# A change to a kernel

A Trainium2 kernel in raw Bass. Each change is traced through the code before it is run; then its result is given, and at the end why.

## The inputs

From the reference program:

~~~python
kernel_name = 'mk_gnn_preln_d4_gnn_r16_1c521f'
~~~

The reference program's inputs, by name, type and shape:

~~~text
x: float32 [3125, 256]
src: int32 [103125]
dst: int32 [103125]
edge_attr_18: float32 [103125, 18]
edge_attr_64: float32 [103125, 64]
edge_type_8: int32 [103125]
edge_weight: float32 [103125]
L0_gnn_Wqkv: float32 [256, 512]
L0_gnn_bqkv: float32 [512]
L0_gnn_Wk_rpe: float32 [18, 128]
L0_gnn_bk_rpe: float32 [128]
L0_gnn_Wq_rpe: float32 [18, 128]
L0_gnn_bq_rpe: float32 [128]
L1_gnn_Wq: float32 [256, 256]
L1_gnn_bq: float32 [256]
L1_gnn_Wk: float32 [256, 256]
L1_gnn_bk: float32 [256]
L1_gnn_Wv: float32 [256, 256]
L1_gnn_bv: float32 [256]
L1_gnn_We: float32 [64, 32]
L1_gnn_be: float32 [32]
L1_gnn_Wo: float32 [256, 256]
L1_gnn_bo: float32 [256]
L1_gnn_ln1_g: float32 [256]
L1_gnn_ln1_b: float32 [256]
L1_gnn_ln2_g: float32 [256]
L1_gnn_ln2_b: float32 [256]
L1_gnn_W1: float32 [256, 1024]
L1_gnn_b1: float32 [1024]
L1_gnn_W2: float32 [1024, 256]
L1_gnn_b2: float32 [256]
L1_gnn_alpha: float32 [1]
L1_gnn_beta: float32 [1]
L2_gnn_weight: float32 [8, 256, 256]
L2_gnn_gamma: float32 [256]
L2_gnn_beta: float32 [256]
L3_gnn_W: float32 [256, 256]
L3_gnn_attn_l: float32 [4, 64]
L3_gnn_attn_r: float32 [4, 64]
L3_gnn_bias: float32 [256]
~~~

## The kernel

This version passes the check below. Parts that the changes do not touch are left out, as marked.

~~~python
from contextlib import ExitStack, contextmanager
import concourse.bass as bass
from concourse import mybir
F32 = mybir.dt.float32
BF16 = mybir.dt.bfloat16
I32 = mybir.dt.int32
ALU = mybir.AluOpType
ACT = mybir.ActivationFunctionType
AX_X = mybir.AxisListType.X
P = 128
N, DIM, E = 3125, 256, 103125
BN = P - 2
NB = -(-N // BN)
NR = NB * BN
LAST = N - (NB - 1) * BN
G = 8
DUOS = G // 2
TI = 808
ISTEPS = TI // G
DUO = 2 * P
# ... lines 21 to 27 stand in the diff
TB = -(-T // P)
TLAST = T - (TB - 1) * P
MAIN = 800
REST = E - MAIN * P
RCOL, RLAST = REST // P, REST % P
BIG = 1e30
DEN_EPS = 1e-16
GROUP = 5
# ... lines 36 to 42 left out
        self.label, self.attrs, self.width, self.words = label, attrs, width, words
# ... lines 44 to 55 left out
            def sbuf(name, shape, dt=F32):
                return ctx.enter_context(nc.sbuf_tensor(f"{label}_{name}", shape, dt))
            @staticmethod
            def sem(name):
                s = nc.alloc_semaphore(f"{label}_{name}")
                sems.append(s)
                return s
# ... lines 63 to 68 left out
def bc(ap, n):
    return ap.unsqueeze(len(ap.shape)).to_broadcast([*ap.shape, n])
# ... lines 71 to 118 left out
def sort_all(nc, C, A, x, by_src, by_dst, projected, kv0, q0):
    ps = C.psum
    ROUND = 4
    ROUNDS = ISTEPS // ROUND
    IOTA, SPARE, TABLE = 7, 1, 6
    PAIRS_OF_ROUNDS = ISTEPS // (2 * ROUND)
    LAST_ROUND = ISTEPS - PAIRS_OF_ROUNDS * 2 * ROUND
    H = projected.shape[1]
    FA = A["edge_attr_64"].shape[1]
    HALF = G // 2
    KV = kv0.shape[1]
    QW = q0.shape[2]
    QSCALE = 8 ** -0.5
    def at(j, b):
        return lambda k, o: j * (ROUND * k) + (b * k + o)
    def turn_of(j, b):
        return j * (ROUND // 2) + b // 2
    def opening(j, b, n):
        return isinstance(j, int) and j * ROUND + b < n
# ... lines 138 to 146 left out
    def rows_main(dram):
        return dram[0:MAIN * P, :].rearrange("(p j) a -> p j a", j=MAIN)
    def rows_rest(dram):
        return dram[MAIN * P:MAIN * P + RCOL * P, :].rearrange("(g p) a -> p g a", p=P)
    with phase(nc, "sort") as ph:
        src_i, dst_i, type_i = (ph.sbuf(name, [P, TI], I32) for name in ("src_i", "dst_i", "type_i"))
        weight = ph.sbuf("weight", [P, TI])
# ... lines 154 to 157 left out
        for K in keys_of:
# ... lines 159 to 181 left out
        earlier = ph.sbuf("earlier", [P, 2, P], BF16)
# ... lines 183 to 308 left out
        with ph.block() as block:
# ... lines 310 to 406 left out
            def _(act):
                def stage(j, b):
                    u = b % 2
                    act.wait_ge(feat_made, at(j, b)(1, 1))
                    act.wait_ge(feat_stored[u], turn_of(j, b) * 16)
                    act.copy(feat_out[:, u], ps[:, 2 + u, 0:HALF * 2 * H].rearrange("p (c w) -> p c w", c=G)).then_inc(feat_staged, 1)
                def take(j, b):
                    act.wait_ge(feat_turned, at(j, b)(1, 1))
                    act.copy(feat_t[:, b % 2], ps[:, 4 + b % 2, :].rearrange("p (i e) -> p i e", i=HALF)).then_inc(feat_taken, 1)
                take(0, 0)
                def body(j, b, ahead, tail):
# ... lines 418 to 421 left out
                    if not tail:
                        act.dma_start(rows_main(projected)[:, bass.ds(at(j, b)(G, 0), G), :], feat_out[:, b % 2]).then_inc(feat_stored[b % 2], 16)
                steps(act, body)
                act.dma_start(rows_rest(projected), feat_out[:, 0, 0:RCOL, :]).then_inc(feat_stored[0], 16)
                act.dma_start(projected[E - RLAST:E, :], feat_out[0:RLAST, 0, RCOL, :]).then_inc(feat_stored[0], 16)
                act.wait_ge(feat_stored[0], (ISTEPS // 2 + 2) * 16)
                act.wait_ge(feat_stored[1], ISTEPS // 2 * 16)
        def scatter(K, attr_dram, words, beside):
            O, A_, rec = K.order, K.order.attrs, K.rec
            reci = rec[:].bitcast(I32)
            name = O.label
# ... lines 433 to 439 stand in the diff
            ranked = ph.sem(f"{name}_ranked")
            table_ready = ph.sem(f"{name}_table_ready")
# ... lines 442 to 444 left out
            pos_ready = ph.sem(f"{name}_pos_ready")
# ... lines 446 to 461 stand in the diff
                @block.gpsimd
                def _(pool):
# ... lines 464 to 470 stand in the diff
                            for c in (2 * d, 2 * d + 1):
                                pool.indirect_dma_start(O.rec, bass.IndirectOffsetOnAxis(ap=pos_i[:, b, c:c + 1], axis=0),
                                                        rec[:, b, c, :], None).then_inc(scattered[b], 16)
                    steps(pool, body)
                    for b in range(ROUND):
                        pool.wait_ge(scattered[b], (ROUNDS + (b == 0)) * P)
                @block.scalar
                def _(act):
                    act.copy(table[0:NB, 0, :], starts[:]).then_inc(table_ready, 1)
                    beside.scalar_start(act)
                    def keys(j, b):
# ... lines 482 to 484 left out
                        act.copy(halves[:, u, :, 1], K.lo_b[:, cols]).then_inc(seg_ready, 1)
# ... lines 486 to 489 left out
                    def record_words(j, b):
                        cols = bass.ds(at(j, b)(G, 0), G)
                        act.wait_ge(scattered[b], j * P)
                        act.sem_inc(words_begun, 1)
# ... lines 494 to 500 left out
                    def body(j, b, ahead, tail):
                        n = at(j, b)
                        for d in range(PAIRS):
                            act.wait_ge(table_moved, n(PAIRS, d + 1))
                            act.wait_ge(looked_up, n(G, 2 * d))
                            act.copy(table[0:NB, (d + 1) % 2, :], ps[0:NB, TABLE, 0:P]).then_inc(table_ready, 1)
                            if ahead and d == 0:
                                if not opening(j, b, 1):
                                    act.wait_ge(pos_ready, n(PAIRS, 0))
# ... lines 510 to 518 left out
                def _(dve):
# ... lines 520 to 530 left out
                    def body(j, b, ahead, tail):
                        n, u = at(j, b), b % 2
                        for h in range(2):
                            dve.wait_ge(keys_ready, n(2, h + 1))
                            for c in range(4 * h, 4 * h + 4):
                                first, mates = (0, P) if c % 2 else (1, 0)
# ... lines 537 to 677 left out
        class SecondPass:
# ... lines 679 to 746 left out
            def scalar(act, j, b, d, tail):
# ... lines 748 to 756 left out
                if b == 2 and d == 1:
                    act.wait_ge(cur_turned, j + 1)
                    act.copy(cur_t[:], ps[:, SPARE, 0:2 * P].rearrange("p (k e) -> p k e", k=2)).then_inc(cur_copied, 1)
# ... lines 760 to 762 left out
        scatter(keys_of[1], projected, [("seg", keys_of[1].seg, False), ("lo", keys_of[1].lo_b, False), ("idx", src_i, True),
                                        ("rel", rel_i, True), ("weight", weight, False)], SecondPass)
        head_in = [ph.sem(f"head_in{i}") for i in range(2)]
        cont_step = ph.sem("cont_step")
        cont_rows = ph.sem("cont_rows")
        with ph.block() as block:
            @block.sync
            def _(sp):
                with nc.allow_non_contiguous_dma(reason="one word per tile"):
# ... lines 772 to 787 stand in the diff
                for i, K in enumerate(keys_of):
                    dve.wait_ge(cont_rows, i + 1)
                    dve.tensor_copy(K.order.cont_all[:, 0:512], ps[:, 2 * i, :])
                    dve.tensor_copy(K.order.cont_all[:, 512:TB * P], ps[:, 2 * i + 1, 0:TB * P - 512])
            @block.tensor
            def _(pe):
                for i, K in enumerate(keys_of):
                    pe.wait_ge(cont_step, 2 * i + 2)
                    for k in range(TB):
                        last = pe.matmul(ps[:, 2 * i + k // 4, P * (k % 4):P * (k % 4) + P],
                                         K.order.cont_key[:, k:k + 1].to_broadcast([P, P]), C.ident[:], start=True, stop=True)
# ... lines 799 to 804 left out
    C = Consts()
    C.psum = ctx.enter_context(nc.psum_tensor("banks", [P, 8, 512], F32))
    C.ident, C.ident_b = sb("ident", [P, P]), sb("ident_b", [P, P], BF16)
    C.lower, C.upper = sb("lower", [P, P]), sb("upper", [P, P])
    C.ones, C.to_next = sb("ones", [P, P]), sb("to_next", [P, P])
    C.zeros_b = sb("zeros_b", [P, P], BF16)
    C.iota, C.iota_i, C.iota_b = sb("iota", [P, P]), sb("iota_i", [P, P], I32), sb("iota_b", [P, P], BF16)
    C.columns, C.minus_p = sb("columns", [P, 2, P]), sb("minus_p", [P, 1])
    C.far_blank = sb("far_blank", [P, DIM + 2 * MOST_HEADS])
    C.far_blanked = nc.alloc_semaphore("far_blanked")
    return C
def make_order(nc, ctx, label, attrs, width, **words):
    def sb(name, shape, dt=F32):
        return ctx.enter_context(nc.sbuf_tensor(f"{label}_{name}", shape, dt))
    O = Order(label, attrs, width, **words)
    O.rec = nc.dram_tensor(f"{label}_records", (EP, width), F32, kind="Internal").ap()
    O.has_edges = sb("has_edges", [P, NB])
    O.duo_block = sb("duo_block", [1, STEPS], I32)
    O.cont_key, O.cont_all = sb("cont_key", [P, TB]), sb("cont_all", [P, TB * P])
    O.blank = sb("blank", [P, G, width])
    O.blanked = nc.alloc_semaphore(f"{label}_blanked")
# ... lines 826 to 829 left out
def edge_layer(nc, C, L, label, tab, q, acc, weights):
    kind, H, O, koff = L.kind, L.heads, L.order, L.koff
    MW, OW, ps = L.msg_width, L.out_width, C.psum
    word0 = 0 if kind < 3 else O.attrs
    RW = O.width - word0
    seg, lo, idx = (O.words[w] - word0 for w in ("seg", "lo", "idx"))
    HG = G * H
    dh = DIM // H
    QW = L.q_width
    DU = PAIRS if kind < 3 else 1
    HOT = F32 if kind < 3 else BF16
    BANKS = (1, 2, 5)
# ... lines 842 to 847 stand in the diff
    def at(j, b):
        return lambda k, o: j * (UNROLL * k) + (b * k + o)
    def size(j):
        return FINAL if isinstance(j, int) and j == ROUNDS - 1 else UNROLL
    def first_steps(j, b, n):
        return isinstance(j, int) and j * UNROLL + b < n
    def before(j, b, lag):
        if b >= lag:
            return j, b - lag
        return None if isinstance(j, int) and j == 0 else (j - 1, UNROLL + b - lag)
# ... lines 858 to 861 left out
    def turn_of(j, b):
        return j * (UNROLL // BUFS) + b // BUFS
    def steps(eng, body):
        for j in repeated(eng, ROUNDS - 1):
            for b in range(UNROLL):
                body(j, b)
        for b in range(FINAL):
            body(ROUNDS - 1, b)
    def drained(body):
        for b in range(FINAL, FINAL + 3):
            body(ROUNDS - 1, b)
    def lagging(j, b, lag):
        if b < size(j):
# ... lines 875 to 881 stand in the diff
        hot_t = ph.sbuf("hot_t", [P, 2, G, P], HOT)
        apart = ph.sbuf("apart", [P, G, P], BF16)
        off = ph.sbuf("off", [P, G, P], BF16)
        lo_b = ph.sbuf("lo_b", [P, G], BF16)
        tied = ph.sbuf("tied", [P, G])
        column = ph.sbuf("column", [P, 2, G])
        seg_wide = ph.sbuf("seg_wide", [P, G, H])
# ... lines 889 to 896 left out
        pair_sums = ph.sbuf("pair_sums", [P, PAIRS, OW])
        if kind == 0:
            K = G // 2 * O.width
            w_attr = ph.sbuf("w_attr", [K, G // 2, 2 * QW])
            attr_t = ph.sbuf("attr_t", [K, 2, 2, P])
        if kind == 3:
            q_left = ph.sbuf("q_left", [P, NB, H])
            q_parts = ph.sbuf("q_parts", [P, NB, 3, H], BF16)
# ... lines 905 to 911 stand in the diff
        lo_rows = ph.sem("lo_rows")
        lo_apart = ph.sem("lo_apart")
# ... lines 914 to 918 left out
        score_done = ph.sem("score_done")
# ... lines 920 to 926 left out
        placed = ph.sem("placed")
# ... lines 928 to 930 left out
        summed = ph.sem("summed")
        sums_copied = ph.sem("sums_copied")
        ends_out = ph.sem("ends_out")
        added = ph.sem("added")
# ... lines 935 to 940 left out
        with ph.block() as block:
            @block.sync
            def _(sp):
                if kind == 0:
                    sp.wait_ge(cleared, 1)
                    for c in range(G // 2):
                        for i, (w, bias) in enumerate(weights):
                            r0 = c * O.width
                            cols = slice(i * QW, i * QW + QW)
                            sp.dma_start(w_attr[r0:r0 + O.attrs, c, cols], w).then_inc(weights_in, 16)
                            r0 += O.words["one"]
# ... lines 952 to 960 stand in the diff
                if kind == 0:
# ... lines 962 to 974 stand in the diff
            def _(pe):
# ... lines 976 to 979 left out
                def spread_lo(j, b, h):
                    n = at(j, b)
                    if h == 0:
                        pe.wait_ge(cols_ready, n(1, 1))
# ... lines 984 to 991 left out
                def front(j, b):
# ... lines 993 to 997 left out
                    if not first_steps(j, b, 3):
# ... lines 999 to 1001 left out
                            pe.wait_ge(tail_copied, n(1, 1) - 3)
# ... lines 1003 to 1009 stand in the diff
                    n = at(j, b)
                    blocks = blocks_of(pe, O, j, b, UNROLL)
                    if kind == 3:
                        pe.wait_ge(hot_t_ready, n(2, 2))
                        pe.wait_ge(edges_used, n(1, 0))
                        for c in range(G):
                            last = pe.matmul(ps[:, 1, 3 * H * c:3 * H * c + 3 * H], hot_t[:, b % 2, c, :],
                                             q_parts[:, bass.ds(blocks[c // 2], 1)].rearrange("p o i h -> p (o i h)"), start=True, stop=True)
                        last.then_inc(at_edges, 1)
                        return
                    for m in pairs:
                        bank = BANKS[(PAIRS * b + m) % 3]
                        out = ps[:, bank, :].rearrange("p (c w) -> p c w", c=2)
                        rows = q[:, bass.ds(blocks[m], 1), :].rearrange("p o w -> p (o w)")
                        if not (isinstance(j, int) and j == 0 and PAIRS * b + m < 3):
                            pe.wait_ge(edges_used, n(PAIRS, m) - 2)
# ... lines 1026 to 1035 left out
                def turn_scores(j, b):
                    n = at(j, b)
                    pe.wait_ge(score_done, n(1, 1))
# ... lines 1039 to 1043 left out
                    pe.sem_inc(turns_begun, 1)
                    pe.transpose(ps[0:HG, 4, P:2 * P], score[:].rearrange("p g h -> p (g h)"), C.ident[:]).then_inc(score_turned, 1)
                def turn_back(j, b):
# ... lines 1047 to 1054 left out
                    pe.sem_inc(turns_begun, 1)
# ... lines 1056 to 1082 left out
                def body(j, b):
                    inside = b < size(j)
                    older, oldest = lagging(j, b, 1), lagging(j, b, 2)
                    ahead, beyond = (after(j, b, 1), after(j, b, 2)) if inside else (None, None)
# ... lines 1087 to 1114 left out
                def body_by_heads(j, b):
                    inside = b < size(j)
                    older, oldest = lagging(j, b, 1), lagging(j, b, 2)
                    ahead, beyond = (after(j, b, 1), after(j, b, 2)) if inside else (None, None)
# ... lines 1119 to 1135 left out
                drained(body)
            @block.scalar
# ... lines 1138 to 1147 stand in the diff
                                   bias=C.minus_p[:]).then_inc(lo_apart, 1)
                def hot_rows(j, b, h):
                    n = at(j, b)
                    if not first_steps(j, b, 2):
# ... lines 1152 to 1166 left out
                def one_hot(j, b, between=None):
                    n = at(j, b)
                    act.wait_ge(placed, n(2, 2))
                    for c in range(G):
                        last = act.activation(off[:, c, :], C.columns[:, c % 2, :], ACT.Abs, bias=column[:, b % 2, c:c + 1], scale=-1.0)
                    last.then_inc(off_ready, 1)
                    if between:
                        move_sums(*between, (2,))
                    if not first_steps(j, b, 2):
                        act.wait_ge(summed, n(PAIRS, 0) - PAIRS)
                    act.wait_ge(off_ready, n(1, 1))
                    act.activation(hot[:, b % 2], off[:], ACT.Relu, bias=1.0, scale=-1.0).then_inc(hot_ready, 1)
# ... lines 1179 to 1185 left out
                def move_sums(j, b, pairs):
# ... lines 1187 to 1190 left out
                    for m in pairs:
                        act.wait_ge(summed, n(PAIRS, m + 1))
# ... lines 1193 to 1211 left out
                def body(j, b):
                    inside = b < size(j)
                    older, oldest = lagging(j, b, 1), lagging(j, b, 2)
                    ahead, beyond = (after(j, b, 1), after(j, b, 2)) if inside else (None, None)
# ... lines 1216 to 1244 left out
                act.wait_ge(ends_out, STEPS * 16)
            @block.vector
            def _(dve):
# ... lines 1248 to 1250 left out
                if kind == 3:
# ... lines 1252 to 1258 left out
                    split(dve.tensor_copy(q_parts[:, :, 1, :], q_left[:]))
                    split(dve.tensor_tensor(q_left[:], q_left[:], q_parts[:, :, 1, :], ALU.subtract))
# ... lines 1261 to 1273 stand in the diff
                    behind = pen[:, b % 3]
                    dve.wait_ge(score_turned, n(1, 1))
# ... lines 1276 to 1290 left out
                def add_sums(j, b, blocks, m):
                    n = at(j, b)
                    dve.wait_ge(sums_copied, n(PAIRS, m + 1))
                    if not (first_steps(j, b, 1) and m == 0):
                        dve.wait_ge(added, n(PAIRS, m))
                    rows = acc[:, bass.ds(blocks[m], 1), :].rearrange("p o w -> p (o w)")
                    dve.tensor_tensor(rows, pair_sums[:, m, :], rows, ALU.add).then_inc(added, 1)
                def weigh(j, b, h):
# ... lines 1299 to 1305 left out
                    dve.tensor_tensor(v4, v4, bc(exps, dh), ALU.mult).then_inc(msg_done, 1)
                def bank_of(b, m):
                    return ps[:, BANKS[(PAIRS * b + m) % 3], :].rearrange("p (c w) -> p c w", c=2)
                def key_half(j, b, h):
                    n, r = at(j, b), b % BUFS
# ... lines 1311 to 1314 left out
                    dve.wait_ge(gathered[r][h], turn_of(j, b) * 64 + 64)
                    if kind == 0:
                        for m in (2 * h, 2 * h + 1):
                            k2 = kv[:, r, 2 * m:2 * m + 2, 0:QW]
                            dve.wait_ge(at_edges, n(PAIRS, m + 1))
                            dve.tensor_tensor(k2, bank_of(b, m)[:, :, 0:QW], k2, ALU.add).then_inc(keyed, 1)
# ... lines 1321 to 1327 stand in the diff
                    for m in (2 * h, 2 * h + 1):
                        k2 = kv[:, r, 2 * m:2 * m + 2, 0:QW]
                        dve.wait_ge(keyed, n(keyed_links, m + 1 if kind == 0 else h + 1))
                        dve.wait_ge(at_edges, n(PAIRS, m + 1))
                        by = bank_of(b, m)[:, :, QW:2 * QW] if kind == 0 else bank_of(b, m)
                        dve.tensor_tensor(k2, by, k2, ALU.mult).then_inc(edges_used, 1)
                def finish_scores(j, b, between):
                    n, r = at(j, b), b % BUFS
                    if kind == 3:
# ... lines 1337 to 1342 left out
                        dve.scalar_tensor_tensor(out=score[:], in0=score_raw[:], scalar=0.2, in1=score_raw[:],
                                                 op0=ALU.mult, op1=ALU.max).then_inc(score_done, 1)
                        return
                    dve.wait_ge(edges_used, n(PAIRS, PAIRS))
                    products = kv[:, r, :, 0:QW].rearrange("p g (h d) -> p g h d", h=H)
                    if kind == 0:
                        dve.wait_ge(score_turned, n(1, 0))
                        dve.tensor_reduce(score[:], products, AX_X, ALU.add).then_inc(score_done, 1)
# ... lines 1351 to 1353 left out
                    dve.tensor_reduce(score_raw[:], products, AX_X, ALU.add).then_inc(keyed, 1)
                    if between:
# ... lines 1356 to 1362 stand in the diff
                    older, oldest, gone = (lagging(j, b, lag) for lag in (1, 2, 3))
                    if kind == 1:
# ... lines 1365 to 1369 left out
                    blocks = blocks_of(dve, O, *gone, UNROLL) if gone else None
# ... lines 1371 to 1397 left out
                    elif gone:
# ... lines 1399 to 1401 left out
def relation_sums(nc, C, O, label, tab, acc):
    word0 = O.attrs
    RW = O.width - word0
# ... lines 1405 to 1444 stand in the diff
                                                bass.IndirectOffsetOnAxis(ap=reci[:, b, c, idx:idx + 1], axis=0)
                                                ).then_inc(gathered[b][c // 4], 16)
                steps(pool, body)
            @block.tensor
# ... lines 1449 to 1489 stand in the diff
        H, OW = L.heads, L.out_width
        self.far_dram = far_dram
        self.conts = ph.sbuf("conts", [P, TB, OW])
        self.same = ph.sbuf("same", [P, TRI, P])
# ... lines 1494 to 1499 left out
        self.far = ph.sbuf("far", [P, NB, OW])
        self.shift = ph.sbuf("shift", [P, 2, GROUP, H])
        self.most = ph.sbuf("most", [P, GROUP, H])
        self.dens = ph.sbuf("dens", [P, 2, GROUP, H])
# ... lines 1504 to 1509 stand in the diff
        self.row_ready = ph.sem("row_ready")
# ... lines 1511 to 1519 left out
        self.far_in = [ph.sem(f"far_in{g}") for g in range(GROUPS)]
# ... lines 1521 to 1525 left out
        H = L.heads
# ... lines 1527 to 1545 left out
def move_parts(act, C, L, S):
    for k in range(TB):
        act.wait_ge(S.conts_summed, k + 1)
        act.copy(S.sums[:, k, 0:L.msg_width], C.psum[:, FAR_BANKS[k % len(FAR_BANKS)], 0:L.msg_width]).then_inc(S.sums_ready, 1)
def store_parts(pool, C, S):
    pool.wait_ge(C.far_blanked, 16 * len(C.far_tables))
    pool.wait_ge(S.node_step, 3)
    for k in range(TB):
        pool.wait_ge(S.sums_ready, k + 1)
        pool.indirect_dma_start(S.far_dram, bass.IndirectOffsetOnAxis(ap=S.row_i[:, k:k + 1], axis=0), S.sums[:, k, :], None
# ... lines 1556 to 1564 stand in the diff
                             ).then_inc(S.node_step, 1)
    dve.wait_ge(S.node_step, 1)
    dve.scalar_tensor_tensor(out=S.spare[:], in0=S.of_node[:], scalar=0.0, in1=S.dump[:], op0=ALU.is_equal, op1=ALU.mult
# ... lines 1568 to 1571 left out
def members(g):
    return range(GROUP * g, GROUP * g + GROUP)
def group_of(g):
    return slice(GROUP * g, GROUP * g + GROUP)
# ... lines 1576 to 1578 left out
        act.wait_ge(S.joined, g)
    act.activation(S.scale[:], S.shift[:], ACT.Exp).then_inc(S.scale_ready, 1)
# ... lines 1581 to 1587 stand in the diff
    dve.tensor_tensor(S.shift[:, 1], far[:, :, MW:MW + H], S.most[:], ALU.subtract).then_inc(S.shift_ready, 1)
def group_scales(dve, L, S, home, has_edges, g):
    H, MW = L.heads, L.msg_width
    own, far = home[:, group_of(g), :], S.far[:, group_of(g), :]
# ... lines 1592 to 1604 left out
def group_join(dve, L, S, home, g, done, extra=0):
    H = L.heads
    dh = DIM // H
    own, far = home[:, group_of(g), :], S.far[:, group_of(g), :]
    heads = lambda t: t[:, :, 0:DIM].rearrange("p b (h d) -> p b h d", h=H)
    dve.wait_ge(S.conts_scaled, 1 + 2 * g + 2)
    dve.tensor_tensor(heads(own), heads(own), bc(S.dens[:, 0], dh), ALU.mult).then_inc(done, 1)
    dve.tensor_tensor(heads(far), heads(far), bc(S.dens[:, 1], dh), ALU.mult).then_inc(done, 1)
    dve.wait_ge(done, (3 + extra) * g + 2)
    dve.tensor_tensor(own[:, :, 0:DIM], own[:, :, 0:DIM], far[:, :, 0:DIM], ALU.add).then_inc(done, 1)
    dve.wait_ge(done, (3 + extra) * g + 3)
    dve.sem_inc(S.joined, 1)
# ... lines 1617 to 1629 left out
def split_parts(nc, C, L, ph, S, beside=Alone):
    H, O, MW, OW, ps = L.heads, L.order, L.msg_width, L.out_width, C.psum
    dh = DIM // H
    with ph.block() as block:
        @block.gpsimd
        def _(pool):
            pool.memset(S.conts[:, TB - 1, :], 0.0).then_inc(S.cleared, 1)
# ... lines 1637 to 1642 stand in the diff
            sp.wait_ge(S.cleared, 1)
            sp.dma_start(S.conts[:, 0:TB - 1, 0:OW],
                         C.ends[0:(TB - 1) * P, 0:OW].rearrange("(b p) w -> p b w", p=P)).then_inc(S.conts_in, 16)
            sp.dma_start(S.conts[0:TLAST, TB - 1, 0:OW], C.ends[(TB - 1) * P:T, 0:OW]).then_inc(S.conts_in, 16)
            beside.sync(sp)
        @block.tensor
        def _(pe):
            pe.wait_ge(S.conts_in, 32)
            for k in range(TB):
                last = pe.transpose(ps[0:H, k // 4, P * (k % 4):P * (k % 4) + P], S.conts[:, k, MW:MW + H], C.ident[:])
# ... lines 1653 to 1663 left out
        def _(dve):
# ... lines 1665 to 1678 left out
            for i in range(TB):
                first = same_column(i, i)
                dve.tensor_scalar(S.same[:, first:first + TB - i, :].rearrange("p k e -> p (k e)"), O.cont_all[:, P * i:TB * P],
                                  O.cont_key[:, i:i + 1], None, ALU.is_equal).then_inc(S.same_ready, 1)
# ... lines 1683 to 1688 left out
            dve.tensor_tensor(v, v, bc(S.factor[:], dh), ALU.mult).then_inc(S.conts_ready, 1)
# ... lines 1690 to 1713 left out
        last = dve.bn_aggr(out=M.moments[:, b, :], in_=M.stats[:, b, :])
# ... lines 1715 to 1726 left out
def join_and_project(nc, C, L, label, far_dram, home, x, tables, x_kept, h_kept, ln, weights, key_bias, q_scale, heads):
    ps, O = C.psum, L.order
    KV = 2 * DIM
    TURNED = 2
    KV_BANK, Q_BANK = (4, 6), (5, 7)
    with phase(nc, label) as ph:
        S = Parts(ph, L, far_dram)
# ... lines 1734 to 1737 left out
        weight = ph.sbuf("weight", [P, 2, KV + DIM])
# ... lines 1739 to 1797 left out
        with ph.block() as block:
# ... lines 1799 to 1884 left out
            def _(dve):
# ... lines 1886 to 1897 left out
                for t in range(GROUPS + 1):
# ... lines 1899 to 1904 left out
                    if inside:
                        group_join(dve, L, S, home, g, x_added, 1)
                        rows = x[:, group_of(g), :]
# ... lines 1908 to 1930 left out
def join_and_forward(nc, C, L, label, far_dram, home, x, rel, x_kept, h_kept, out_w, out_b, alpha_dram, ln, w1, b1, w2, b2, beta_dram, rel_w):
    ps, O = C.psum, L.order
# ... lines 1933 to 1941 left out
    with phase(nc, label) as ph:
        S = Parts(ph, L, far_dram)
# ... lines 1944 to 2001 left out
        with ph.block() as block:
# ... lines 2003 to 2049 left out
            def _(pe):
# ... lines 2051 to 2110 left out
                for stage_name, g in stages_of_forward():
                    first, last_block = GROUP * g, GROUP * g + GROUP - 1
# ... lines 2113 to 2153 left out
            def _(act):
# ... lines 2155 to 2186 left out
                for stage_name, g in stages_of_forward():
                    first, last_block = GROUP * g, GROUP * g + GROUP - 1
# ... lines 2189 to 2259 left out
def batch_norm_and_tables(nc, C, label, agg, x, right, feat, gamma_dram, beta_dram, w_dram, att_l_dram, att_r_dram):
    ps = C.psum
    H = att_l_dram.shape[0]
    DH = DIM // H
    WIDE = DIM + 2 * H
    SUM, SQUARES, TURNED, PRODUCT = 0, 1, 2, 4
    with phase(nc, label) as ph:
# ... lines 2267 to 2273 left out
        weight = ph.sbuf("weight", [P, 2, WIDE])
# ... lines 2275 to 2288 left out
        summed = ph.sem("summed")
# ... lines 2290 to 2296 left out
        added = ph.sem("added")
# ... lines 2298 to 2310 left out
        with ph.block() as block:
# ... lines 2312 to 2403 left out
            def _(dve):
# ... lines 2405 to 2421 left out
                for g in range(GROUPS):
                    part = agg[:, GROUP * g:GROUP * g + GROUP, :]
# ... lines 2424 to 2466 left out
def combine(nc, C, L, label, far_dram, home, target, bias_dram, out):
    O = L.order
    with phase(nc, label) as ph:
        S = Parts(ph, L, far_dram)
# ... lines 2471 to 2487 left out
        with ph.block() as block:
# ... lines 2489 to 2510 left out
            def _(dve):
                rows_of_parts(dve, S)
                dve.wait_ge(bias_added, GROUPS)
                for g in range(GROUPS):
# ... lines 2515 to 2517 left out
                    rows = target[:, group_of(g), :]
                    dve.tensor_tensor(rows, rows, home[:, group_of(g), 0:DIM], ALU.add).then_inc(x_added, 1)
def build(nc, A, out):
    with ExitStack() as ctx:
        C = make_constants(nc, ctx)
        by_src = make_order(nc, ctx, "by_src", 18, 24, one=18, seg=19, lo=20, idx=21)
        by_dst = make_order(nc, ctx, "by_dst", 32, 40, seg=32, lo=33, idx=34, rel=35, weight=36)
        C.orders = (by_src, by_dst)
        x = ctx.enter_context(nc.sbuf_tensor("x", [P, NB, DIM], F32))
        def table(name, rows, cols):
            return nc.dram_tensor(name, (rows, cols), F32, kind="Internal").ap()
        build_constants(nc, C)
        C.ends = table("ends", TB * P, DIM + 2 * MOST_HEADS)
        C.far_tables = [(heads, table(f"far{i}", FAR_ROWS + TB * P, DIM + 2 * heads))
                        for i, heads in enumerate((16, 8, A["L3_gnn_attn_l"].shape[0]))]
# ... lines 2533 to 2536 left out
        with nc.sbuf_tensor("acc0", [P, NB, L.out_width], F32) as acc:
# ... lines 2538 to 2547 left out
        with nc.sbuf_tensor("acc1", [P, NB, L.out_width], F32) as acc:
# ... lines 2549 to 2557 left out
        with nc.sbuf_tensor("right3", [P, NB, H3], F32) as right:
            with nc.sbuf_tensor("agg2", [P, NB, DIM], F32) as agg:
# ... lines 2560 to 2562 left out
            with nc.sbuf_tensor("acc3", [P, NB, L.out_width], F32) as acc:
# ... lines 2564 to 2586 left out
~~~

## The check

Each version is built for the chip and then run in the instruction-level simulator with its race detector on. The run must end, and the outputs must be finite and agree with the reference within bounds. A version can fail by a data race, a semaphore race, a deadlock, NaN or inf, wrong values, a read of memory that it has not written, or a refusal by the build. The simulator fills memory that was never written with NaN and refuses most reads of bytes that still belong to an earlier tile.

## Change 1, to the kernel above

~~~diff
--- before.py
+++ after.py
@@ -21,7 +21,7 @@
 T = 856
 STEPS = T // G
 PAIRS = G // 2
-BUFS, BUFS2 = 4, 3
+BUFS, BUFS2 = 4, 6
 BLANK_LO = 200.0
 BLANK_SEG = 4000.0
 EP = T * P
@@ -433,7 +433,7 @@
             hot_ready = ph.sem(f"{name}_hot_ready")
             seg_ready = ph.sem(f"{name}_seg_ready")
             words_ready = ph.sem(f"{name}_words_ready")
-            attrs_in = [ph.sem(f"{name}_attrs_in{b}") for b in range(ROUND)]
+            attrs_in = [ph.sem(f"{name}_attrs_in{u}") for u in range(ROUND // 2)]
             turned = ph.sem(f"{name}_turned")
             turned_copied = ph.sem(f"{name}_turned_copied")
             keys_ready = ph.sem(f"{name}_keys_ready")
@@ -446,16 +446,22 @@
             scattered = [ph.sem(f"{name}_scattered{b}") for b in range(ROUND)]
             scatters_begun = ph.sem(f"{name}_scatters_begun")
             words_begun = ph.sem(f"{name}_words_begun")
+            loads_begun = ph.sem(f"{name}_loads_begun")
             with ph.block() as block:
                 @block.sync
                 def _(sp):
                     def body(j, b, ahead, tail):
-                        sp.wait_ge(scattered[b], j * P)
-                        if not tail:
-                            sp.dma_start(rec[:, b, :, 0:A_], rows_main(attr_dram)[:, bass.ds(at(j, b)(G, 0), G), :]).then_inc(attrs_in[b], 16)
-                        else:
-                            sp.dma_start(rec[:, b, 0:RCOL, 0:A_], rows_rest(attr_dram)).then_inc(attrs_in[b], 16)
-                            sp.dma_start(rec[0:RLAST, b, RCOL, 0:A_], attr_dram[E - RLAST:E, :]).then_inc(attrs_in[b], 16)
+                        if tail:
+                            sp.wait_ge(scattered[b], j * P)
+                            sp.dma_start(rec[:, b, 0:RCOL, 0:A_], rows_rest(attr_dram)).then_inc(attrs_in[0], 16)
+                            sp.dma_start(rec[0:RLAST, b, RCOL, 0:A_], attr_dram[E - RLAST:E, :]).then_inc(attrs_in[0], 16)
+                        elif b % 2 == 0:
+                            sp.wait_ge(scattered[b], j * P)
+                            sp.sem_inc(loads_begun, 1)
+                            sp.wait_ge(scattered[b + 1], j * P)
+                            sp.dma_start(rec[:, b:b + 2, :, 0:A_],
+                                         rows_main(attr_dram)[:, bass.ds(at(j, b)(G, 0), 2 * G), :].rearrange("p (s c) a -> p s c a", s=2)
+                                         ).then_inc(attrs_in[b // 2], 16)
                         beside.sync(sp, j, b, tail)
                     steps(sp, body)
                     beside.sync_end(sp)
@@ -464,7 +470,7 @@
                     pool.wait_ge(O.blanked, 16)
                     def body(j, b, ahead, tail):
                         pool.wait_ge(words_ready, at(j, b)(1, 1))
-                        pool.wait_ge(attrs_in[b], j * 16 + (32 if tail else 16))
+                        pool.wait_ge(attrs_in[b // 2], j * 16 + (32 if tail else 16))
                         for d in range(PAIRS):
                             pool.wait_ge(pos_ready, at(j, b)(PAIRS, d + 1))
                             pool.sem_inc(scatters_begun, 1)
@@ -772,16 +778,16 @@
                     for i, K in enumerate(keys_of):
                         O = K.order
                         seg_word = O.rec[0:EP].rearrange("(t q) w -> q t w", q=P)[:, :, O.words["seg"]]
-                        for tile, q, lag in ((K.seg_head, 0, 0), (K.seg_prev, P - 1, 1)):
-                            for k in range(TB):
-                                first, last = max(k * P - lag, 0), min((k + 1) * P, T) - lag
-                                p0 = lag if k == 0 else 0
-                                sp.dma_start(tile[p0:p0 + last - first, k:k + 1],
-                                             seg_word[q, first:last].rearrange("(t o) -> t o", o=1)).then_inc(head_in[i], 16)
+                        whole = (TB - 1) * P
+                        sp.dma_start(K.seg_head[:, 0:TB - 1], seg_word[0, 0:whole].rearrange("(k p) -> p k", p=P)).then_inc(head_in[i], 16)
+                        sp.dma_start(K.seg_head[0:TLAST, TB - 1:TB], seg_word[0, whole:T].rearrange("(t o) -> t o", o=1)).then_inc(head_in[i], 16)
+                        sp.dma_start(K.seg_prev[1:P, 0:1], seg_word[P - 1, 0:P - 1].rearrange("(t o) -> t o", o=1)).then_inc(head_in[i], 16)
+                        sp.dma_start(K.seg_prev[:, 1:TB - 1], seg_word[P - 1, P - 1:whole - 1].rearrange("(k p) -> p k", p=P)).then_inc(head_in[i], 16)
+                        sp.dma_start(K.seg_prev[0:TLAST, TB - 1:TB], seg_word[P - 1, whole - 1:T - 1].rearrange("(t o) -> t o", o=1)).then_inc(head_in[i], 16)
             @block.vector
             def _(dve):
                 for i, K in enumerate(keys_of):
-                    dve.wait_ge(head_in[i], 16 * 2 * TB)
+                    dve.wait_ge(head_in[i], 16 * 5)
                     dve.tensor_tensor(K.seg_prev[:], K.seg_prev[:], K.seg_head[:], ALU.is_equal).then_inc(cont_step, 1)
                     dve.wait_ge(cont_step, 2 * i + 1)
                     dve.tensor_tensor(K.order.cont_key[:], K.seg_prev[:], K.seg_head[:], ALU.mult).then_inc(cont_step, 1)
@@ -842,6 +848,7 @@
     LO_BANKS = (3, 3) if kind < 3 else (3, 2)
     SEG_BANK = {0: 4, 1: 0, 3: 5}[kind]
     UNROLL = 12
+    LOAD = 4
     ENDS = 96
     ROUNDS = -(-STEPS // UNROLL)
     FINAL = STEPS - (ROUNDS - 1) * UNROLL
@@ -875,7 +882,7 @@
             return before(j, b, lag)
         return (j, b - lag) if b - lag < FINAL else None
     with phase(nc, label) as ph:
-        rec = ph.sbuf("rec", [P, BUFS, G, RW])
+        rec = ph.sbuf("rec", [P, UNROLL, G, RW])
         reci = rec[:].bitcast(I32)
         kv = ph.sbuf("kv", [P, BUFS, G, koff + OW])
         hot = ph.sbuf("hot", [P, 2, G, P])
@@ -905,7 +912,7 @@
             right = ph.sbuf("right", [P, G, H])
         cleared = ph.sem("cleared")
         weights_in = ph.sem("weights_in")
-        rec_in = [ph.sem(f"rec_in{b}") for b in range(BUFS)]
+        rec_in = [ph.sem(f"rec_in{i}") for i in range(UNROLL // LOAD)]
         gathered = [[ph.sem(f"gathered{b}{h}") for h in range(2)] for b in range(BUFS)]
         gathers_begun = ph.sem("gathers_begun")
         cols_ready = ph.sem("cols_ready")
@@ -952,9 +959,13 @@
                             sp.dma_start(w_attr[r0:r0 + 1, c, cols], bias.rearrange("(o n) -> o n", o=1)).then_inc(weights_in, 16)
                 records = O.rec.rearrange("(t p) w -> p t w", p=P)
                 def body(j, b):
-                    if not first_steps(j, b, BUFS):
-                        sp.wait_ge(score_done, at(j, b)(1, 1) - BUFS)
-                    sp.dma_start(rec[:, b % BUFS], records[:, bass.ds(j * (UNROLL * G) + b * G, G), word0:O.width]).then_inc(rec_in[b % BUFS], 16)
+                    if b % LOAD:
+                        return
+                    some = min(LOAD, size(j) - b)
+                    if not first_steps(j, b, UNROLL):
+                        sp.wait_ge(score_done, at(j, b)(1, some) - UNROLL)
+                    sp.dma_start(rec[:, b:b + some].rearrange("p s c w -> p (s c) w"),
+                                 records[:, bass.ds(j * (UNROLL * G) + b * G, some * G), word0:O.width]).then_inc(rec_in[b // LOAD], 16)
                 steps(sp, body)
             @block.gpsimd
             def _(pool):
@@ -962,13 +973,13 @@
                     pool.memset(w_attr[:], 0.0).then_inc(cleared, 1)
                 def body(j, b):
                     r = b % BUFS
-                    pool.wait_ge(rec_in[r], turn_of(j, b) * 16 + 16)
+                    pool.wait_ge(rec_in[b // LOAD], j * 16 + 16)
                     if not first_steps(j, b, BUFS):
                         pool.wait_ge(summed, at(j, b)(PAIRS, PAIRS) - BUFS * PAIRS)
                     pool.sem_inc(gathers_begun, 1)
                     for c in range(G):
                         pool.indirect_dma_start(kv[:, r, c, 0:koff + DIM], None, tab,
-                                                bass.IndirectOffsetOnAxis(ap=reci[:, r, c, idx:idx + 1], axis=0)
+                                                bass.IndirectOffsetOnAxis(ap=reci[:, b, c, idx:idx + 1], axis=0)
                                                 ).then_inc(gathered[r][c // 4], 16)
                 steps(pool, body)
             @block.tensor
@@ -1003,7 +1014,7 @@
                     if kind == 0:
                         for u in range(2):
                             pe.transpose(ps[0:K, 0, P * u:P * u + P],
-                                         rec[:, b % BUFS, 4 * u:4 * u + 4, :].rearrange("p c w -> p (c w)"), C.ident[:])
+                                         rec[:, b, 4 * u:4 * u + 4, :].rearrange("p c w -> p (c w)"), C.ident[:])
                     pe.matmul(ps[0:HG, SEG_BANK, 0:P], seg_wide[:].rearrange("p g h -> p (g h)"), C.to_next[:],
                               start=True, stop=True).then_inc(front_turned, 1)
                 def expand(j, b, pairs):
@@ -1138,10 +1149,9 @@
             def _(act):
                 ends_rows = C.ends[0:T, 0:OW].rearrange("(i q) w -> q i w", q=2)
                 def columns(j, b):
-                    r = b % BUFS
-                    act.wait_ge(rec_in[r], turn_of(j, b) * 16 + 16)
-                    act.copy(lo_b[:], rec[:, r, :, lo])
-                    act.copy(seg_wide[:], rec[:, r, :, seg:seg + 1].to_broadcast([P, G, H])).then_inc(cols_ready, 1)
+                    act.wait_ge(rec_in[b // LOAD], j * 16 + 16)
+                    act.copy(lo_b[:], rec[:, b, :, lo])
+                    act.copy(seg_wide[:], rec[:, b, :, seg:seg + 1].to_broadcast([P, G, H])).then_inc(cols_ready, 1)
                 def part(j, b, h):
                     act.wait_ge(lo_rows, at(j, b)(2, h + 1))
                     act.activation(apart[:, 4 * h:4 * h + 4, :], ps[:, LO_BANKS[h], :].rearrange("p (c e) -> p c e", c=4), ACT.Abs,
@@ -1261,13 +1271,13 @@
                     split(dve.tensor_copy(q_parts[:, :, 2, :], q_left[:]))
                 def tie(j, b):
                     n = at(j, b)
-                    dve.tensor_tensor(tied[:], rec[:, b % BUFS, :, seg], O.cont_all[:, bass.ds(n(G, 0), G)], ALU.is_equal).then_inc(placed, 1)
+                    dve.tensor_tensor(tied[:], rec[:, b, :, seg], O.cont_all[:, bass.ds(n(G, 0), G)], ALU.is_equal).then_inc(placed, 1)
                 def place(j, b):
                     n = at(j, b)
                     if not first_steps(j, b, 2):
                         dve.wait_ge(off_ready, n(1, 0) - 1)
                     dve.wait_ge(placed, n(2, 1))
-                    dve.scalar_tensor_tensor(out=column[:, b % 2, :], in0=tied[:], scalar=float(BN), in1=rec[:, b % BUFS, :, lo],
+                    dve.scalar_tensor_tensor(out=column[:, b % 2, :], in0=tied[:], scalar=float(BN), in1=rec[:, b, :, lo],
                                              op0=ALU.mult, op1=ALU.max).then_inc(placed, 1)
                 def scan(j, b, beside):
                     n = at(j, b)
@@ -1321,7 +1331,7 @@
                     if kind == 1:
                         t = slice(4 * h, 4 * h + 4)
                         k4 = kv[:, r, t, 0:QW].rearrange("p c (h d) -> p c h d", h=H)
-                        ep = rec[:, r, t, 0:dh].unsqueeze(2).to_broadcast([P, 4, H, dh])
+                        ep = rec[:, b, t, 0:dh].unsqueeze(2).to_broadcast([P, 4, H, dh])
                         dve.tensor_tensor(k4, k4, ep, ALU.add).then_inc(keyed, 1)
                 def multiply_half(j, b, h):
                     n, r = at(j, b), b % BUFS
@@ -1356,7 +1366,7 @@
                         between()
                     dve.wait_ge(keyed, n(keyed_links, 3))
                     dve.wait_ge(score_turned, n(1, 0))
-                    wt = rec[:, r, :, O.words["weight"]:O.words["weight"] + 1].to_broadcast([P, G, H])
+                    wt = rec[:, b, :, O.words["weight"]:O.words["weight"] + 1].to_broadcast([P, G, H])
                     dve.tensor_tensor(score[:], score_raw[:], wt, ALU.mult).then_inc(score_done, 1)
                 def body(j, b):
                     inside = b < size(j)
@@ -1405,40 +1415,52 @@
     lo, idx = O.words["lo"] - word0, O.words["rel"] - word0
     ps = C.psum
     BUFS = BUFS2
+    SETS = 3
+    LOAD = 3
+    IOTA = 7
     ROUNDS = -(-STEPS // BUFS)
     FINAL = STEPS - (ROUNDS - 1) * BUFS
     def at(j, b):
         return lambda k, o: j * (BUFS * k) + (b * k + o)
+    def opening(j, b, n):
+        return isinstance(j, int) and j * BUFS + b < n
     def steps(eng, body):
         for j in repeated(eng, ROUNDS - 1):
             for b in range(BUFS):
                 body(j, b, (j, b + 1) if b < BUFS - 1 else (j + 1, 0))
         for b in range(FINAL):
             body(ROUNDS - 1, b, (ROUNDS - 1, b + 1) if b < FINAL - 1 else None)
+    def sum_of(b, m):
+        return ps[:, 2 * (b % SETS) + m // 2, DIM * (m % 2):DIM * (m % 2) + DIM]
     with phase(nc, label) as ph:
         rec = ph.sbuf("rec", [P, BUFS, G, RW])
         reci = rec[:].bitcast(I32)
         rows = ph.sbuf("rows", [P, BUFS, G, DIM])
-        hot = ph.sbuf("hot", [P, BUFS, G, P])
+        hot = ph.sbuf("hot", [P, SETS, G, P])
         cleared = ph.sem("cleared")
-        rec_in = [ph.sem(f"rec_in{b}") for b in range(BUFS)]
+        rec_in = [ph.sem(f"rec_in{i}") for i in range(BUFS // LOAD)]
         gathered = [[ph.sem(f"gathered{b}{h}") for h in range(2)] for b in range(BUFS)]
         gathers_begun = ph.sem("gathers_begun")
         hot_ready = ph.sem("hot_ready")
-        summed = ph.sem("summed")
+        step_summed = ph.sem("step_summed")
         added = ph.sem("added")
         with ph.block() as block:
             @block.sync
             def _(sp):
                 records = O.rec.rearrange("(t p) w -> p t w", p=P)
                 def body(j, b, ahead):
-                    sp.wait_ge(summed, (j * BUFS + b) * PAIRS - (BUFS - 1) * PAIRS) if not (isinstance(j, int) and j == 0) else None
-                    sp.dma_start(rec[:, b], records[:, bass.ds(j * (BUFS * G) + b * G, G), word0:O.width]).then_inc(rec_in[b], 16)
+                    if b % LOAD:
+                        return
+                    some = min(LOAD, (FINAL if isinstance(j, int) and j == ROUNDS - 1 else BUFS) - b)
+                    if not opening(j, b, BUFS):
+                        sp.wait_ge(step_summed, at(j, b)(1, some) - BUFS)
+                    sp.dma_start(rec[:, b:b + some].rearrange("p s c w -> p (s c) w"),
+                                 records[:, bass.ds(j * (BUFS * G) + b * G, some * G), word0:O.width]).then_inc(rec_in[b // LOAD], 16)
                 steps(sp, body)
             @block.gpsimd
             def _(pool):
                 def body(j, b, ahead):
-                    pool.wait_ge(rec_in[b], j * 16 + 16)
+                    pool.wait_ge(rec_in[b // LOAD], j * 16 + 16)
                     pool.sem_inc(gathers_begun, 1)
                     for c in range(G):
                         pool.indirect_dma_start(rows[:, b, c, :], None, tab,
@@ -1449,41 +1471,47 @@
             def _(pe):
                 def body(j, b, ahead):
                     n = at(j, b)
+                    if not opening(j, b, SETS):
+                        pe.wait_ge(added, n(PAIRS, 0) - (SETS - 1) * PAIRS)
                     pe.wait_ge(hot_ready, n(1, 1))
                     for m in range(PAIRS):
                         if m % 2 == 0:
                             pe.wait_ge(gathered[b][m // 2], j * 64 + 64)
-                        if not (isinstance(j, int) and j == 0 and b == 0):
-                            pe.wait_ge(added, n(PAIRS, m) - (PAIRS - 1))
                         for c in (2 * m, 2 * m + 1):
-                            last = pe.matmul(ps[:, m, 0:DIM], hot[:, b, c, :], rows[:, b, c, :],
+                            last = pe.matmul(sum_of(b, m), hot[:, b % SETS, c, :], rows[:, b, c, :],
                                              start=(c % 2 == 0), stop=(c % 2 == 1))
-                        last.then_inc(summed, 1)
+                    last.then_inc(step_summed, 1)
                 steps(pe, body)
             @block.vector
             def _(dve):
-                dve.tensor_copy(ps[:, 7, 0:P], C.iota[:]).then_inc(cleared, 1)
+                dve.tensor_copy(ps[:, IOTA, 0:P], C.iota[:]).then_inc(cleared, 1)
                 dve.wait_ge(cleared, 1)
                 def one_hot(j, b):
-                    if not (isinstance(j, int) and j == 0):
-                        dve.wait_ge(summed, at(j, b)(PAIRS, 0) - (BUFS - 1) * PAIRS)
-                    dve.wait_ge(rec_in[b], j * 16 + 16)
-                    dve.tensor_tensor(hot[:, b], ps[:, 7, 0:P].unsqueeze(1).to_broadcast([P, G, P]), bc(rec[:, b, :, lo], P),
+                    if not opening(j, b, SETS):
+                        dve.wait_ge(step_summed, at(j, b)(1, 1) - SETS)
+                    dve.wait_ge(rec_in[b // LOAD], j * 16 + 16)
+                    dve.tensor_tensor(hot[:, b % SETS], ps[:, IOTA, 0:P].unsqueeze(1).to_broadcast([P, G, P]), bc(rec[:, b, :, lo], P),
                                       ALU.is_equal).then_inc(hot_ready, 1)
                 one_hot(0, 0)
                 dve.memset(acc[:], 0.0).then_inc(cleared, 1)
                 dve.wait_ge(cleared, 2)
+                one_hot(0, 1)
                 def body(j, b, ahead):
                     n = at(j, b)
+                    beyond = None
                     if ahead:
-                        one_hot(*ahead)
+                        beyond = (ahead[0], ahead[1] + 1) if ahead[1] < BUFS - 1 else (ahead[0] + 1, 0)
+                        if isinstance(beyond[0], int) and beyond[0] * BUFS + beyond[1] >= STEPS:
+                            beyond = None
+                    if beyond:
+                        one_hot(*beyond)
                     blocks = blocks_of(dve, O, j, b, BUFS)
+                    dve.wait_ge(step_summed, n(1, 1))
                     for m in range(PAIRS):
-                        dve.wait_ge(summed, n(PAIRS, m + 1))
-                        if not (isinstance(j, int) and j == 0 and b == 0 and m == 0):
+                        if not (opening(j, b, 1) and m == 0):
                             dve.wait_ge(added, n(PAIRS, m))
                         part = acc[:, bass.ds(blocks[m], 1), :].rearrange("p o w -> p (o w)")
-                        dve.tensor_tensor(part, ps[:, m, 0:DIM], part, ALU.add).then_inc(added, 1)
+                        dve.tensor_tensor(part, sum_of(b, m), part, ALU.add).then_inc(added, 1)
                 steps(dve, body)
 class Parts:
     def __init__(self, ph, L, far_dram):
@@ -1504,6 +1532,7 @@
         self.inverse = ph.sbuf("inverse", [P, 2, GROUP, H])
         self.scale = ph.sbuf("scale", [P, 2, GROUP, H])
         self.cleared = ph.sem("cleared")
+        self.far_cleared = ph.sem("far_cleared")
         self.dump_ready = ph.sem("dump_ready")
         self.conts_in = ph.sem("conts_in")
         self.max_turned = ph.sem("max_turned")
@@ -1556,9 +1585,10 @@
                                 ).then_inc(S.far_out, 16)
 def load_parts(sp, S):
     sp.wait_ge(S.far_out, 16 * TB)
+    sp.wait_ge(S.far_cleared, 1)
     for g in range(GROUPS):
-        for b in members(g):
-            sp.dma_start(S.far[:, b, :], S.far_dram[b * BN:b * BN + P, :]).then_inc(S.far_in[g], 16)
+        rows = S.far_dram[GROUP * g * BN:GROUP * (g + 1) * BN, :]
+        sp.dma_start(S.far[0:BN, group_of(g), :], rows.rearrange("(b p) w -> p b w", p=BN)).then_inc(S.far_in[g], 16)
 def rows_of_parts(dve, S):
     dve.wait_ge(S.dump_ready, 2)
     dve.scalar_tensor_tensor(out=S.of_node[:], in0=S.at_last[:], scalar=BLANK_SEG, in1=S.at_last[:], op0=ALU.is_lt, op1=ALU.mult
@@ -1581,7 +1611,7 @@
 def group_maxima(dve, L, S, home, g):
     H, MW = L.heads, L.msg_width
     own, far = home[:, group_of(g), :], S.far[:, group_of(g), :]
-    dve.wait_ge(S.far_in[g], 16 * GROUP)
+    dve.wait_ge(S.far_in[g], 16)
     dve.tensor_tensor(S.most[:], far[:, :, MW:MW + H], own[:, :, MW:MW + H], ALU.max).then_inc(S.post_step, 1)
     dve.wait_ge(S.post_step, 5 * g + 1)
     dve.tensor_tensor(S.shift[:, 0], own[:, :, MW:MW + H], S.most[:], ALU.subtract).then_inc(S.shift_ready, 1)
@@ -1637,6 +1667,8 @@
             pool.iota(S.dump_i[:], pattern=[[P, TB]], base=FAR_ROWS + 1, channel_multiplier=1).then_inc(S.dump_ready, 1)
             pool.wait_ge(S.dump_ready, 1)
             pool.tensor_copy(S.dump[:], S.dump_i[:]).then_inc(S.dump_ready, 1)
+            pool.wait_ge(S.dump_ready, 2)
+            pool.memset(S.far[96:P], 0.0).then_inc(S.far_cleared, 1)
             beside.gpsimd(pool)
         @block.sync
         def _(sp):
~~~

### Trace

1. The diff, hunk by hunk.
- BUFS2 goes from 3 to 6.
- scatter: `attrs_in` shrinks to 2 semaphores, `loads_begun` is new, one DMA loads slots b and b+1, Pool waits on `attrs_in[b // 2]`.
- Head loads: 14 DMAs become 5 per order, the wait becomes `16 * 5`.
- edge_layer: `rec` gets UNROLL = 12 slots, LOAD = 4, 3 `rec_in` semaphores; readers index `rec[:, b]`.
- relation_sums: `rec` and `rows` have 6 slots, `hot` 3, sums lie in banks 0 to 5 through `sum_of`, `summed` becomes `step_summed`, `one_hot` runs two steps ahead.
- Parts: `far_cleared`, a Pool memset of `S.far[96:P]`, one `far` load of 126 partitions per group, wait 16.

2. scatter loads. ISTEPS = 101, ROUNDS = 25, the tail is j = 25, b = 0. Both slots are guarded: `scattered[b]` and `scattered[b + 1]` at `j * P`, which is 8 scatters × 16 per turn. `attrs_in[u]` gains 16 per round, so steps 2u and 2u+1 both wait 16j+16. In the tail, 400 + 32 = 432 equals `25 * 16 + 32`. Can round j+1's load fill round j's count? It issues only after the scatters of both slots of round j, which follow both Pool waits. Rows read for j = 24, b = 2 are 784 to 800, inside MAIN = 800. `steps` and `beside.sync` are left out. The counts agree.

3. Head loads. TB = 7, whole = 768, TLAST = 88. `seg_head[p, k]` is tile 128k+p, as before. `seg_prev[:, 1:6]` reads tiles 127 to 766, 640 = 5 × 128, so column k partition p is 128k+p−1; the old range started at `k * P - lag`, the same. The last column reads 767 to 854, 88 words. The written cells are the old ones, five DMAs give 80. Each DMA has 128 × 6 one-word runs, far under the descriptor limit, inside `allow_non_contiguous_dma`.

4. edge_layer `rec`. STEPS = 107, ROUNDS = 9, FINAL = 11. The load for steps s to s+3 overwrites those of steps s−12 to s−9 and waits `score_done` ≥ s + 4 − 12 = s−8, which is step s−9 finished. The old wait released slot s−4 at s−3, the same rule of "that step scored". For j = 8, b = 8: some = 3, wait 104+3−12 = 95, slots 8 to 10 last held steps 92 to 94. Tiles 832 to 856 are in range. `rec_in[i]` gains 16 per round and readers wait 16j+16. A cycle? Step s needs its load, which needs scores only up to s−9 or earlier; readers run at most three steps ahead, and `lagging` and `before` return b within 0 to 11. None forms.

5. edge_layer space. The growth is 8 × 8 × RW × 4 bytes: 6144 for width 24, 10240 for width 40, 2048 for RW = 8. `kv` sizes and other tiles are left out, so the total cannot be formed. `x` is 25600 bytes, `kv` about 4 × 8 × (256 + 288) × 4 = 69632 if koff is 256, `acc` about 28800.

6. relation_sums space. `rows` goes from 24576 to 49152 bytes, `hot` stays 12288, `rec` is 1536; with `x` and `agg2` at 25600 each the sum is well below 208 KiB.

7. relation_sums `rec`. ROUNDS = 18, FINAL = 5. The load at s (b = 0 or 3) overwrites steps s−6 to s−4 and waits `step_summed` ≥ s−3, meaning step s−4 is summed. That step's matmuls waited on `gathered` and `hot_ready`, so both readers of `rec` are done. Last load: j = 17, b = 3, some = 2, wait 105+2−6 = 101, slots 3 and 4 held steps 99 and 100. Covered.

8. `rows`. Pool has no wait on PE; the gathers into `rows[:, b]` for step s follow `rec_in`, whose load followed the summing of step s−6 or later. The overwrite is ordered through that chain, and so is the `gathered` count of 64 per half.

9. `hot`. `one_hot(s)` writes `hot[s % 3]` after `step_summed` ≥ s−2, step s−3 summed. The increment rides on the last of eight matmuls; the Trainium skill, "TensorE: Matmul & The Clock Gate", states that matmuls end in program order, so it covers all eight. b % 3 equals s % 3 since 6 divides by 3. Calls: steps 0 and 1 before the loop, s+2 in body s. At s = 104, ahead is (17,3), beyond (17,4) = 106. At s = 105, beyond (17,5) = 107 ≥ STEPS gives None. At j = 16, b = 4, beyond is (17,0). `hot_ready` reaches 107.

10. Cycle test. Body s calls `one_hot(s+2)`, which needs `step_summed` ≥ s and the load of step s+2. Take s+2 = 6: the load needs `step_summed` ≥ 3, step 2; DVE is in body 4, and of DVE's signals PE step 2 needed only `hot_ready` 3. Take s+2 = 9: it needs step 5 summed, PE step 5 needs `added` ≥ 20−8 = 12, given by body 2. PE step s needs `hot_ready` s+1, from body s−2. Every wait points backwards.

11. PSUM banks. Step s uses banks 2(s%3) and 2(s%3)+1; iota is bank 7. PE waits `added` ≥ 4s−8, all adds of step s−3, the previous user. DVE reads only after the entire step is summed, so it never shares a bank with PE. Two groups now share a bank: m = 0 at columns 0 to 256, m = 1 at 256 to 512. The Trainium skill, "PSUM — Partial Sum Buffer", says a starting matmul clears the written-bits of the bank but keeps the data. Group 0 is complete (start, then stop) before group 1 starts, so nothing accumulates onto cleared bits. Each add has one PSUM input, and `added` chains the `acc` updates.

12. `far`. Group g reads rows 630g to 630g+630; `far[p, b]` is row 126b+p as before for p < 126. Partitions 126 and 127 now come from `pool.memset(S.far[96:P], 0.0)`, SBUF, starting on a quadrant. The memset overlaps the DMA on partitions 96 to 125, and `sp.wait_ge(S.far_cleared, 1)` orders them; DVE's read follows `far_in`, hence the memset. The destination is 128 − 2 partitions by 5 × OW contiguous, one DMA, 16. The memset is in `split_parts`; the call sites of `load_parts` are left out.

13. Values on partitions 126 and 127. They held the next block's far rows, finite; they are now 0. `most` = max(0, own), shifts are at most 0, and the exponentials are finite. Can a zero denominator arise? The far factor meets a far denominator of 0; `group_scales` and the use of DEN_EPS are left out. Nodes occupy partitions below BN = 126, so these two partitions are padding on the printed lines.

14. Weighing. No printed wait falls short and no cycle appears. What remains open is unseen: SBUF totals in edge_layer, the denominators of step 13, and the handling of two sequencer waits before the paired scatter load, which `sem_inc(loads_begun, 1)` separates. The riskiest new access is the PE write into a shared bank, closed by `pe.wait_ge(added, n(PAIRS, 0) - (SETS - 1) * PAIRS)` and `dve.wait_ge(step_summed, n(1, 1))`. The version is expected to pass.

Verdict before the run: it passes the check (chance of passing: 77 in 100).

### Result

The version failed with a data race.

~~~text
RaceCondition: Serialization hazard (Pool instruction with Q7 core 0 writing SBUF partitions 96-111 then Pool instruction with Q7 core 6 writing SBUF partitions 96-111): the earlier instruction is Pool instruction #2529 and engine Pool is only synchronized with Pool instructions through #2528 when the current instruction issues; two Q7 cores both reading, or both writing, the same 16 SBUF partitions at the same time can corrupt data and hang the Pool engine (seen on trn2 hardware). Make the Pool engine wait for the earlier instruction's completion before it issues the current one.
Earlier instruction:
I-16426 :  PL Memset wait:S[tables1_dump_ready]>=2 out=[dt.float32@tables1_far_set+691200:[[7200, 32], [1, 7200]]] mode=Const constant=0  update:S[tables1_far_cleared]++1
Current instruction:
I-16428 :  PL TensorScalarPtr wait:S[tables1_offset_done]>=1 out=[dt.float32@tables1_weight_set:[[1536, 128], [1, 512]]] in=[dt.float32@tables1_weight_set:[[1536, 128], [1, 512]], dt.float32@tables1_gain_set:[[2, 128], [1, 1]]] op0=AluOpType.mult reverse0=False op1=AluOpType.bypass reverse1=False apply_transpose=False is_tensor_scalar_addr=False is_scalar_tensor_tensor=False is_tensor_tensor_scan=False negate_second_output=False  update:S[tables1_weights_scaled]++1
~~~

## Trying a fix

The earlier instruction is the Pool memset of `S.far[96:P]`: 32 partitions from 96, update `far_cleared`. Q7 cores are counted from the operand's start, so core 0 writes partitions 96-111. The current one, likely issued by `beside.gpsimd(pool)`, scales `weight` on all 128 partitions; there core 6 writes 96-111. It waits only for `offset_done`. Pool is synchronized through #2528, and the memset is #2529: the wait `dump_ready` >= 2 precedes it, and only SP waits for `far_cleared`. The added partial memset set this off; the tensors need not overlap. Pool must wait for the memset's completion before further Pool compute. A wait in `split_parts` covers every `beside` and later block. The other printed Pool memsets and the iota start at partition 0, so no second place needs this.

~~~diff
--- before.py
+++ after.py
@@ -1670,4 +1670,5 @@
             pool.wait_ge(S.dump_ready, 2)
             pool.memset(S.far[96:P], 0.0).then_inc(S.far_cleared, 1)
+            pool.wait_ge(S.far_cleared, 1)
             beside.gpsimd(pool)
         @block.sync
~~~

Pool now sees `far_cleared` at 1 before `beside.gpsimd(pool)`, so core 0 has finished partitions 96-111 when core 6 starts on them. The memset itself depends only on `dump_ready`, which Pool has already reached, so no cycle can form; SP's count stays 1. No space changes. The remaining risk lies in later phases that the failed run did not reach: `relation_sums` with its shared banks, and the zeroed partitions 126 and 127. The printed counts there hold, so passing is likely. Chance of passing: 84 in 100.

The patched version passed the check.

The run passed, which confirms the diagnosis and shows no second fault behind it; the patched version was not run on a chip. The patch cures the fault: Pool gets a real wait for the memset's completion. It gives up only the overlap of that memset with the Pool instructions after it. That `beside.gpsimd(pool)` issues the scaling is a guess at left-out lines, marked as likely in the try. No other printed place needs mending.

## Why change 1 failed

The deciding rule comes from the message: two Q7 cores must not both read, or both write, the same 16 SBUF partitions at once. Here both write, and the two tensors share no byte. The Trainium skill, "GPSIMD Engine Reference", agrees that consecutive Pool instructions are no barrier between cores.

Before the change, the instruction in front of `beside.gpsimd(pool)` was the `tensor_copy` into `S.dump`, likely on all 128 partitions, hence the same core per partition.

The trace in hindsight. Step 12 examined the memset only against other engines: "The memset overlaps the DMA on partitions 96 to 125, and `sp.wait_ge(S.far_cleared, 1)` orders them". It took "SBUF, starting on a quadrant" as enough for Pool and never visited the next line, `beside.gpsimd(pool)`.

The body of `beside.gpsimd` is left out, but the printed code gave the sign. The change put `pool.wait_ge(S.dump_ready, 2)` before the memset, although the memset shares no data with `S.dump`, and put no Pool wait after it.

Step 14 therefore named the wrong riskiest access, and its "No printed wait falls short" missed that the line after the memset had no Pool wait in front of it. Step 3 is loose: only the largest DMA has 128 × 6 = 768 runs; the others have 88, 127, 640 and 88. The counts of steps 9 and 11 hold on recount.

To carry over. When a change adds a Pool compute instruction whose operand starts at another partition than those of the Pool instructions around it, such as `[96:P]` beside full tiles, find the pairs in which different cores both read, or both write, the same 16 partitions. Each such pair in one block, before or after the new instruction, needs a Pool wait for the earlier one's completion or an explicit drain between the two, even where the tensors differ or the other instruction sits in a called helper.
